# A change to a kernel

A Trainium2 kernel in raw Bass. Each change is traced through the code before it is run; then its result is given, and at the end why.

## The inputs

The reference program's inputs, by name, type and shape:

~~~text
x: float32 [32, 32, 256]
cond_2048: float32 [32, 256]
L0_cond_W_ih: float32 [256, 768]
L0_cond_W_hh: float32 [256, 768]
L0_cond_b_ih: float32 [768]
L0_cond_b_hh: float32 [768]
L0_ffn_w_router: float32 [256, 128]
L0_ffn_w_gate: float32 [256, 1024]
L0_ffn_w_up: float32 [256, 1024]
L0_ffn_w_down: float32 [128, 256]
L0_ffn_amplitudes: float32 [128, 8, 2]
L0_ffn_expert_scale: float32 [128]
L0_ffn_shared_w_gate: float32 [256, 256]
L0_ffn_shared_w_up: float32 [256, 256]
L0_ffn_shared_w_down: float32 [256, 256]
~~~

## The kernel

This version passes the check below. Parts that the changes do not touch are left out, as marked.

~~~python
from contextlib import ExitStack
import concourse.bass as bass
from concourse import mybir
F32 = mybir.dt.float32
F32R = mybir.dt.float32r
BF16 = mybir.dt.bfloat16
ALU = mybir.AluOpType
ACT = mybir.ActivationFunctionType
B, T, D = 32, 32, 256
P = 128
Q = 32
NJ = P // Q
FJ = D // NJ
KB = D // P
TC = P // B
NC = T // TC
E, K, I = 128, 8, 128
TOPK, EPS = 4, 1e-8
UW = 256
NU = K * I // UW + 1
NB = 3
LOWEST, HIGHEST = -3.0e38, 3.0e38
HN, R, Z, IN = 0, FJ, 2 * FJ, 3 * FJ
WARM = 16
SKEW = 2
EARLY = [4, 5, 6, 7, 10, 11, 14, 15, 18, 19, 22, 23, 26, 27, 30, 31]
EARLY_PAIRS = [[0], [1], [2], [3, 4], [5], [6, 7]]
TURN_PAIR = {1: 2, 2: 4, 3: 6}
KEEP_PAIR_SCALAR = {1: 2}
KEEP_PAIR_VECTOR = {2: 4, 3: 6}
HI_AT = [(0, 0), (0, 0), (0, 2), (2, 4), (4, 6), (6, 8), (8, 10)]
LO_VECTOR_AT = [[], [], [], [], [], [3], [5], [7]]
LO_POOL_AT = [[], [], [], [0], [1], [2], [4], [6], [8, 9]]
NE = len(EARLY)
def build(nc, x, cond, w_ih, w_hh, b_ih, b_hh, w_router, w_gate, w_up, w_down, amplitudes, expert_scale,
          sw_gate, sw_up, sw_down, out):
    with ExitStack() as ctx:
        def sb(name, shape, dt=F32):
            return ctx.enter_context(nc.sbuf_tensor(name, shape, dt))
        def bank(name):
            return ctx.enter_context(nc.psum_tensor(name, [P, 512], F32))
        def sem(name):
            return ctx.enter_context(nc.semaphore(name))
# ... lines 44 to 64 left out
        psum_k = sb("psum_k", [P, 1])
        prec = sb("prec", [P, 1])
        scale_e = sb("scale_e", [P, 1])
        mix = sb("mix", [P, K])
        xT = sb("xT", [P, NC, KB, TC * B])
        xtok = sb("xtok", [P, NC, D])
        h0 = sb("h0", [P, FJ])
        hT0 = sb("hT0", [P, FJ])
        hT = sb("hT", [P, 2, KB, TC, B])
        hThi = sb("hThi", [P, 3, KB, TC, B], F32R)
        hTlo = sb("hTlo", [P, 3, KB, TC, B], F32R)
        hhalf = sb("hhalf", [P, FJ])
        trz = sb("trz", [P, 2 * FJ])
        m = sb("m", [P, FJ])
        pre = sb("pre", [P, FJ])
        sc_mul = sb("sc_mul", [P, FJ, 2])
        sc_add = sb("sc_add", [P, FJ, 2])
        sc_out = sb("sc_out", [P, FJ, 2])
        th = sb("th", [P, 2, UW])
        p1 = sb("p1", [P, 2, UW])
# ... lines 85 to 104 left out
        dlo = sb("dlo", [P, 2, 3, P], F32R)
        ot = sb("ot", [P, 2, D])
        gates = [bank("gates0"), bank("gates1")]
        unit_bank = [bank(f"unit{n}") for n in range(NB)]
        route = bank("route")
        turned = bank("turned")
        down = bank("down")
        LOGITS, EMT, COEF = slice(0, 2 * E), slice(2 * E, 3 * E), slice(3 * E, 3 * E + K)
        last_turned, last_down = gates[1], gates[0]
        early_bank = unit_bank + [turned, down]
        scaled_up = qc[:, 0:2 * UW].rearrange("p (n c) -> p n c", n=2)
        ld_bias = sem("ld_bias")
        ld_wih = sem("ld_wih")
        ld_whh = sem("ld_whh")
        ld_h0 = sem("ld_h0")
        ld_xfirst = sem("ld_xfirst")
        ld_xrest = sem("ld_xrest")
        ld_mix = sem("ld_mix")
        ld_routed = [sem(f"ld_routed{pair}") for pair in range(2)]
        ld_shared = sem("ld_shared")
        ld_router = sem("ld_router")
        ld_down = sem("ld_down")
        zeroed = sem("zeroed")
        const_ready = sem("const_ready")
        omz_ready = sem("omz_ready")
        empty_ready = sem("empty_ready")
# ... lines 131 to 154 left out
        hhalf_ready = sem("hhalf_ready")
        hThi_ready = sem("hThi_ready")
        hTlo_ready = sem("hTlo_ready")
        logits_ready = sem("logits_ready")
        unit_ready = sem("unit_ready")
# ... lines 160 to 174 left out
        down_ready = sem("down_ready")
        out_ready = sem("out_ready")
        stored = [sem("stored0"), sem("stored1")]
        TOPK_STEPS = 7
        MIX_STEPS = 5
        PIECES = [(u, s) for u in range(NU) for s in range(KB)]
        LO_VECTOR = sum(LO_VECTOR_AT, [])
        LO_POOL = sum(LO_POOL_AT, [])
        LAST = NC - 1
        block = ctx.enter_context(nc.Block())
        def pairs(w):
            return w.rearrange("(p s) n -> p s n", s=KB)
        def natural(tile, columns):
            return tile[:, columns].rearrange("p (c s) -> p c s", s=KB)
        def by_block(tile, a):
            return tile[:, :, a].rearrange("p (s c) -> p c s", s=KB)
        def unit_order(p):
            return list(range(NU)) if p < NC - 1 else [NU - 1] + list(range(NU - 1))
        def load_x(queue, steps, c0, c1, loaded):
            for t in steps:
                queue.dma_start(xtok[Q * t:Q * (t + 1), c0:c1, :],
                                x.rearrange("b (c t) d -> t b c d", t=TC)[t, :, c0:c1]).then_inc(loaded, 16)
        def x_block(t, s):
            return xT[:, t // TC, s, B * (t % TC):B * (t % TC + 1)]
        def store_last(queue, steps):
            queue.wait_ge(out_ready, NC)
            for t in steps:
                queue.dma_start(out.rearrange("b (c t) d -> c t b d", t=TC)[LAST, t],
                                ot[Q * t:Q * (t + 1), LAST % 2, :]).then_inc(stored[LAST % 2], 16)
        @block.sync
        def _(sp):
            load_x(sp, range(0, 2), 0, 2, ld_xfirst)
            for s in range(KB):
                sp.dma_start(wih[:, s, :], pairs(w_ih)[:, s, :]).then_inc(ld_wih, 16)
            sp.dma_start(whh[:, :, 0:D], pairs(w_hh)[:, :, 2 * D:3 * D]).then_inc(ld_whh, 16)
            sp.dma_start(whh[:, :, D:3 * D], pairs(w_hh)[:, :, 0:2 * D]).then_inc(ld_whh, 16)
            load_x(sp, range(TC), 2, NC, ld_xrest)
            sp.dma_start(rraw[:, :, :], pairs(w_router)).then_inc(ld_router, 16)
            for pair in range(2):
                cols = slice(2 * UW * pair, 2 * UW * (pair + 1))
                for a, w in enumerate((w_gate, w_up)):
                    sp.dma_start(wraw[:, :, a, cols], pairs(w)[:, :, cols])\
                        .then_inc(ld_routed[pair], 16)
            for a, w in enumerate((sw_gate, sw_up)):
                sp.dma_start(wraw[:, :, a, K * I:K * I + 2 * I], pairs(w))\
                    .then_inc(ld_shared, 16)
            sp.dma_start(amp[:, :, :], amplitudes).then_inc(ld_mix, 16)
            sp.dma_start(scale_e[:, :], expert_scale.rearrange("(e o) -> e o", o=1)).then_inc(ld_mix, 16)
            sp.dma_start(draw[:, 0, :], w_down).then_inc(ld_down, 16)
            sp.dma_start(draw[:, 1:3, :], sw_down.rearrange("(s p) n -> p s n", p=P)).then_inc(ld_down, 16)
            def store(p):
                sp.wait_ge(out_ready, p + 1)
                sp.dma_start(out.rearrange("b (c t) d -> c t b d", t=TC)[p], ot[:, p % 2, :])\
                    .then_inc(stored[p % 2], 16)
            for p in range(LAST):
                store(p)
            store_last(sp, range(0, TC // 2))
            sp.wait_ge(stored[0], 16 * (NC // 2))
            sp.wait_ge(stored[1], 16 * (NC // 2 - 1) + 16 * TC)
        @block.gpsimd
        def _(pool):
            pool.wait_ge(zeroed, 2)
            pool.affine_select(out=pick4[:, :, :], in_=pick4[:, :, :], compare_op=ALU.not_equal, fill=1.0,
                               base=0, pattern=[[-1, NJ], [0, Q]], channel_multiplier=1).then_inc(const_ready, 1)
            pool.affine_select(out=ident[:, :], in_=ident[:, :], compare_op=ALU.not_equal, fill=1.0,
                               base=0, pattern=[[-1, P]], channel_multiplier=1).then_inc(const_ready, 1)
            pool.wait_ge(bias_ready, 1)
            pool.tensor_copy(early[:, :, HN:HN + FJ],
                             bias[:, HN:HN + FJ].rearrange("p (o c) -> p o c", o=1).to_broadcast([P, NE, FJ]))\
                .then_inc(early_hn, 1)
            def halves(t):
                c, k = t // TC, t % TC
                pool.wait_ge(hT_ready, t + 2)
                if k == 0 and c >= 3:
                    pool.wait_ge(unit_ready, NU * (c - 2))
                pool.tensor_copy(hThi[:, c % 3, :, k, :], hT[:, c % 2, :, k, :]).then_inc(hThi_ready, 1)
                pool.wait_ge(hThi_ready, t + 1)
                pool.tensor_tensor(hTlo[:, c % 3, :, k, :], hT[:, c % 2, :, k, :],
                                   hThi[:, c % 3, :, k, :].bitcast(F32), ALU.subtract).then_inc(hTlo_ready, 1)
            def scale_basis(p, part):
                if part == 0:
                    pool.wait_ge(coef_ready, p + 1)
                pool.wait_ge(q_ready, NU * p + 2 * (part + 1))
                ks, cols = slice(K // 2 * part, K // 2 * (part + 1)), slice(K // 2 * I * part, K // 2 * I * (part + 1))
                pool.tensor_tensor(qc[:, cols].rearrange("p (k i) -> p k i", i=I),
                                   q[:, p % 2, cols].rearrange("p (k i) -> p k i", i=I),
                                   coef[:, p % 2, ks].rearrange("p (k o) -> p k o", o=1).to_broadcast([P, K // 2, I]),
                                   ALU.mult).then_inc(pool_mix, 1)
            def add_basis(p):
                pool.wait_ge(pool_mix, MIX_STEPS * p + 2)
                pool.tensor_tensor(half[:, :], qc[:, 0:4 * I], qc[:, 4 * I:8 * I], ALU.add).then_inc(pool_mix, 1)
                pool.wait_ge(pool_mix, MIX_STEPS * p + 3)
                pool.tensor_tensor(quarter[:, :], half[:, 0:2 * I], half[:, 2 * I:4 * I], ALU.add)\
                    .then_inc(pool_mix, 1)
                pool.wait_ge(pool_mix, MIX_STEPS * p + 4)
                if p >= 1:
                    pool.wait_ge(turned_ready, p)
                pool.tensor_tensor(mixed[:, :], quarter[:, 0:I], quarter[:, I:2 * I], ALU.add)\
                    .then_inc(pool_mix, 1)
            def lo_piece(i):
                u, s = PIECES[i]
                cols = slice(UW * u, UW * (u + 1))
                pool.wait_ge(w_hi, i + 2)
                for a in range(2):
                    last = pool.tensor_tensor(wlo[:, s, a, cols], wraw[:, s, a, cols], whi[:, s, a, cols].bitcast(F32),
                                              ALU.subtract)
                last.then_inc(w_lo_pool, 1)
            def lo_down():
                pool.wait_ge(w_hi, len(PIECES) + 2)
                for a in range(3):
                    last = pool.tensor_tensor(dlo_w[:, a, :], draw[:, a, :], dhi_w[:, a, :].bitcast(F32), ALU.subtract)
                last.then_inc(w_lo_pool, 1)
            def mixing(f):
                p, k = f // TC, f % TC
                if p >= 0 and k == 3:
                    scale_basis(p, 0)
                if p >= 1 and k == 0:
                    scale_basis(p - 1, 1)
                    add_basis(p - 1)
            for c in range(NC):
                for k in range(TC):
                    t = TC * c + k
                    halves(t)
                    if t < len(LO_POOL_AT):
                        for i in LO_POOL_AT[t]:
                            lo_piece(i)
                    if t == TC + SKEW + 4:
# ... lines 302 to 307 left out
            scaled = q[:, LAST % 2, :]
            pool.wait_ge(q_ready, NU * LAST + 3)
            pool.tensor_tensor(half[:, 0:2 * I], scaled[:, 0:2 * I], scaled[:, 2 * I:4 * I], ALU.add)\
                .then_inc(tail_mix, 1)
            pool.wait_ge(tail_mix, 1)
            pool.wait_ge(q_ready, NU * LAST + 4)
            pool.tensor_tensor(quarter[:, :], half[:, 0:2 * I], scaled[:, 4 * I:6 * I], ALU.add).then_inc(tail_mix, 1)
        @block.scalar
        def _(act):
            for name, dst in ((b_ih, bi4), (b_hh, bh4)):
                act.dma_start(dst[:, :, :], name.rearrange("(g j c) -> j g c", g=3, j=NJ)).then_inc(ld_bias, 16)
            load_x(act, range(2, 4), 0, 2, ld_xfirst)
            act.dma_start(h0[:, :], cond.rearrange("b (j c) -> j b c", j=NJ)).then_inc(ld_h0, 16)
            def keep_bias():
                act.wait_ge(bias_raised, 1)
                act.activation(bias[:, :], down[:, 0:4 * FJ], ACT.Copy).then_inc(bias_ready, 1)
            def load_gates(t):
                if t == 2:
                    act.wait_ge(bias_ready, 1)
                if t == EARLY[0]:
                    act.wait_ge(early_hn, 1)
                if t in EARLY:
                    act.wait_ge(early_ready, EARLY.index(t) // 2 + 1)
                act.activation(gates[t % 2][:, 0:4 * FJ], early[:, EARLY.index(t), :] if t in EARLY else bias[:, :],
                               ACT.Copy).then_inc(gates_loaded, 1)
            def keep_x_pair(c):
                act.wait_ge(x_raised, c + 2)
                act.activation(xT[:, c:c + 2, :, :].rearrange("p c s n -> p (c s n)"), route[:, 0:4 * P], ACT.Copy)\
                    .then_inc(x_pair_turned, 1)
            def tanh_rz(t):
                act.wait_ge(gates_ready, t + 1)
                act.activation(trz[:, :], gates[t % 2][:, R:R + 2 * FJ], ACT.Tanh, scale=0.5).then_inc(rz_ready, 1)
                act.wait_ge(rz_ready, t + 1)
                act.activation(by_block(sc_mul, 1), natural(trz, slice(FJ, 2 * FJ)), ACT.Copy, bias=0.5, scale=-0.5)\
                    .then_inc(omz_ready, 1)
            def tanh_n(t):
                act.wait_ge(pre_ready, t + 1)
                act.activation(by_block(sc_add, 0), natural(pre, slice(0, FJ)), ACT.Tanh).then_inc(n_ready, 1)
            def hi_router():
                act.wait_ge(ld_router, 16)
                act.activation(wrouter[:, :, 0, :], rraw[:, :, :], ACT.Copy).then_inc(w_hi, 1)
            def hi_pieces(first, end):
                for u, s in PIECES[first:end]:
                    cols = slice(UW * u, UW * (u + 1))
                    act.wait_ge(ld_routed[u // 2] if u < NU - 1 else ld_shared, 16 * 2)
                    act.activation(whi[:, s, :, cols], wraw[:, s, :, cols], ACT.Copy).then_inc(w_hi, 1)
            def hi_down():
                act.wait_ge(ld_down, 32)
                act.activation(dhi_w[:, :, :], draw[:, :, :], ACT.Copy).then_inc(w_hi, 1)
            def tanh_gate(n):
                act.wait_ge(unit_ready, n + 1)
                if n >= 2:
                    act.wait_ge(p1_ready, n - 1)
                act.activation(th[:, n % 2, :], unit_bank[n % NB][:, 0:UW], ACT.Tanh, scale=0.5)\
                    .then_inc(th_ready, 1)
            def softmax_exp(p):
                act.wait_ge(topk_step, TOPK_STEPS * p + 3)
                act.activation(ex[:, :], lx[:, 0:E], ACT.Exp, bias=negmax[:, :], accum_out=exsum[:, :])\
                    .then_inc(ex_ready, 1)
            def copy_emT(p):
                act.wait_ge(emT_turned, p + 1)
                act.activation(emT[:, :], route[:, EMT], ACT.Copy).then_inc(emT_ready, 1)
            def scale_up(u):
                n = NU * LAST + 1 + u
                act.wait_ge(unit_ready, n + 1)
                if u == 0:
                    act.wait_ge(coef_ready, NC)
                    act.wait_ge(pool_mix, MIX_STEPS * (LAST - 1) + 3)
                if u >= 2:
                    act.wait_ge(q_ready, n - 1)
                for k in range(2):
                    last = act.activation(scaled_up[:, u % 2, I * k:I * (k + 1)],
                                          unit_bank[n % NB][:, UW + I * k:UW + I * (k + 1)], ACT.Copy,
                                          scale=coef[:, LAST % 2, 2 * u + k:2 * u + k + 1])
                last.then_inc(up_scaled, 1)
            def hi_turned(p, source, parts, step):
                act.wait_ge(turned_ready, step)
                if p >= 2:
                    act.wait_ge(down_ready, p - 1)
                act.activation(dhi[:, p % 2, parts, :], source[:, 0:3 * P].rearrange("p (a b) -> p a b", a=3)[:, parts],
                               ACT.Copy).then_inc(dhi_ready, 1)
            def prepare(t):
                if t + 2 < T:
                    load_gates(t + 2)
                if t == 1:
                    hi_router()
                if t in KEEP_PAIR_SCALAR:
                    keep_x_pair(KEEP_PAIR_SCALAR[t])
                if t < len(HI_AT):
                    hi_pieces(*HI_AT[t])
# ... lines 398 to 417 left out
            keep_bias()
            for c in range(NC):
                for k in range(TC):
                    t = TC * c + k
# ... lines 422 to 430 left out
            copy_emT(LAST)
            for u in range(NU - 1):
                scale_up(u)
                tanh_gate(NU * LAST + 1 + u)
                if u == 0:
                    hi_turned(LAST, last_turned, slice(1, 3), LAST)
                if u == 1:
                    hi_turned(LAST - 1, turned, slice(0, 3), LAST + 1)
            hi_turned(LAST, last_turned, slice(0, 1), LAST + 2)
            store_last(act, range(TC // 2, TC))
        @block.tensor
        def _(pe):
            def spread_bias(dst):
                for j in range(NJ):
                    last = pe.matmul(dst[Q * j:Q * (j + 1), 0:4 * FJ], pick4[:, j, :], bsum[:, :],
                                     start=True, stop=True, skip_group_check=True)
                return last
            def turn_x(c, dst, half):
                pe.wait_ge(ld_xfirst if c < 2 else ld_xrest, 16 * TC)
                for s in range(KB):
                    last = pe.transpose(dst[:, 2 * P * half + P * s:2 * P * half + P * (s + 1)],
                                        xtok[:, c, :].rearrange("p (f s) -> p s f", s=KB)[:, s, :], ident[:, :])
                last.then_inc(x_raised, 1)
            def wait_x(t):
                c = t // TC
                if c < 2:
                    pe.wait_ge(x_turned, c + 1)
                elif c < 4:
                    pe.wait_ge(x_pair_turned, 1)
                else:
                    pe.wait_ge(x_turned, c // 2 + 1)
            def x_part(t):
                g = gates[t % 2]
                if t < 2 or t % TC == 0 or t - 1 in EARLY:
                    wait_x(t)
                if t >= 2:
                    pe.wait_ge(gates_loaded, t - 1)
                if t == 0:
                    pe.wait_ge(ld_wih, 32)
                for s in range(KB):
                    for j in range(NJ):
                        pe.matmul(g[Q * j:Q * (j + 1), R:4 * FJ], x_block(t, s),
                                  wih[:, s, :].rearrange("p (g j c) -> p j g c", g=3, j=NJ)[:, j],
                                  start=False, stop=False, skip_group_check=True)
            def early_x_pair(n):
                dst = early_bank[n % len(early_bank)]
                if n == 0:
                    pe.wait_ge(bias_ready, 1)
                if n >= len(early_bank):
                    pe.wait_ge(early_ready, n - len(early_bank) + 1)
                for a, t in enumerate(EARLY[2 * n:2 * n + 2]):
                    wait_x(t)
                    for s in range(KB):
                        for j in range(NJ):
                            last = pe.matmul(dst[Q * j:Q * (j + 1), 4 * FJ * a + R:4 * FJ * (a + 1)], x_block(t, s),
                                             wih[:, s, :].rearrange("p (g j c) -> p j g c", g=3, j=NJ)[:, j],
                                             start=(s == 0), stop=(s == KB - 1), skip_group_check=True)
                last.then_inc(early_raised, 1)
            def turn_x_pair(c):
                wait_x(TC * (c - 1))
                turn_x(c, route, 0)
                turn_x(c + 1, route, 1)
            def h_part(t):
                pe.wait_ge(hT_ready, t + 1)
# ... lines 495 to 499 left out
                for s in range(KB):
                    for j in range(NJ):
                        st = hT0[:, B * s:B * (s + 1)] if t == 0 else hT[:, (t - 1) // TC % 2, s, (t - 1) % TC, :]
                        last = pe.matmul(g[Q * j:Q * (j + 1), HN:HN + 3 * FJ], st,
                                         whh[:, s, :].rearrange("p (g j c) -> p j g c", g=3, j=NJ)[:, j],
                                         start=False, stop=(s == KB - 1), skip_group_check=True)
                last.then_inc(gates_ready, 1)
            def three(dst, p, cols, blocks):
                for s in blocks:
                    for n, (st, w) in enumerate(((hThi, whi), (hThi, wlo), (hTlo, whi))):
                        last = pe.matmul(dst, st[:, p % 3, s, :, :].rearrange("p t b -> p (t b)"), w[:, s, :, cols],
                                         start=(s == 0 and n == 0), stop=(s == KB - 1 and n == 2))
                return last
            def logits(p):
                pe.wait_ge(hThi_ready, TC * (p + 1))
                if p == 0:
                    pe.wait_ge(w_lo, 1)
                else:
                    pe.wait_ge(coef_ready, p)
                for s in range(KB):
                    pe.matmul(route[:, LOGITS], hThi[:, p % 3, s, :, :].rearrange("p t b -> p (t b)"),
                              wrouter[:, s, :, :].rearrange("p a e -> p (a e)"),
                              start=(s == 0), stop=False, skip_group_check=True)
                pe.wait_ge(hTlo_ready, TC * (p + 1))
                for s in range(KB):
                    last = pe.matmul(route[:, 0:E], hTlo[:, p % 3, s, :, :].rearrange("p t b -> p (t b)"),
                                     wrouter[:, s, 0, :], start=False, stop=(s == KB - 1), skip_group_check=True)
                last.then_inc(logits_ready, 1)
            def unit(n, blocks):
                p = n // NU
                u = unit_order(p)[n % NU]
                if p == 0:
                    for s in blocks:
                        i = PIECES.index((u, s))
                        if i in LO_VECTOR:
                            pe.wait_ge(w_lo, LO_VECTOR.index(i) + 2)
                        else:
                            pe.wait_ge(w_lo_pool, LO_POOL.index(i) + 1)
                if n >= NB and 0 in blocks:
                    pe.wait_ge(q_ready, n - NB + 1)
                last = three(unit_bank[n % NB][:, :].rearrange("p (g n) -> p g n", g=2), p,
                             slice(UW * u, UW * (u + 1)), blocks)
                if KB - 1 in blocks:
                    last.then_inc(unit_ready, 1)
            def turn_em(p):
                pe.wait_ge(topk_step, TOPK_STEPS * p + 5)
                pe.transpose(route[:, EMT], em[:, :], ident[:, :]).then_inc(emT_turned, 1)
            def coefficients(p):
                if p == 0:
                    pe.wait_ge(mix_step, 6)
                pe.wait_ge(emT_ready, p + 1)
                pe.matmul(route[:, COEF], emT[:, :], mix[:, :], start=True, stop=True).then_inc(coef_psum, 1)
            def turn_hidden(p):
                pe.wait_ge(q_ready, NU * (p + 1))
                pe.wait_ge(pool_mix, MIX_STEPS * (p + 1))
                if p >= 1:
                    pe.wait_ge(dlo_ready, p)
                pe.transpose(turned[:, 0:P], mixed[:, :], ident[:, :])
                pe.transpose(turned[:, P:2 * P], shared[:, p % 2, 0:P], ident[:, :])
                pe.transpose(turned[:, 2 * P:3 * P], shared[:, p % 2, P:2 * P], ident[:, :]).then_inc(turned_ready, 1)
            def project(p):
                if p == 0:
                    pe.wait_ge(w_lo_pool, len(LO_POOL) + 1)
                pe.wait_ge(dlo_ready, p + 1)
                if p >= 1:
                    pe.wait_ge(out_ready, p)
                for a in range(3):
                    for n, (st, w) in enumerate(((dhi, dhi_w), (dhi, dlo_w), (dlo, dhi_w))):
                        last = pe.matmul(down[:, 0:D], st[:, p % 2, a, :], w[:, a, :],
                                         start=(a == 0 and n == 0), stop=(a == 2 and n == 2))
                last.then_inc(down_ready, 1)
            def last_shared_turned():
                pe.wait_ge(q_ready, NU * LAST + 1)
                for a in range(1, 3):
                    last = pe.transpose(last_turned[:, P * a:P * (a + 1)], shared[:, LAST % 2, P * (a - 1):P * a],
                                        ident[:, :])
                last.then_inc(turned_ready, 1)
            def last_shared_projected():
                pe.wait_ge(dlo_last, 1)
                for a in range(1, 3):
                    for n, (st, w) in enumerate(((dhi, dhi_w), (dhi, dlo_w), (dlo, dhi_w))):
                        pe.matmul(last_down[:, 0:D], st[:, LAST % 2, a, :], w[:, a, :],
                                  start=(a == 1 and n == 0), stop=False, skip_group_check=True)
            def last_mixed_turned():
                pe.wait_ge(tail_mix, 2)
                for n, part in enumerate((quarter[:, 0:I], quarter[:, I:2 * I], q[:, LAST % 2, 6 * I:7 * I],
                                          q[:, LAST % 2, 7 * I:8 * I])):
                    if n == 2:
                        pe.wait_ge(q_ready, NU * NC)
                    last = pe.matmul(last_turned[:, 0:P], part, ident[:, :], start=(n == 0), stop=(n == 3))
                last.then_inc(turned_ready, 1)
            def last_mixed_projected():
                pe.wait_ge(dhi_ready, LAST + 2)
                for n, (st, w) in enumerate(((dhi, dhi_w), (dhi, dlo_w), (dlo, dhi_w))):
                    if n == 2:
                        pe.wait_ge(dlo_last, 2)
                    last = pe.matmul(last_down[:, 0:D], st[:, LAST % 2, 0, :], w[:, 0, :],
                                     start=False, stop=(n == 2), skip_group_check=True)
                last.then_inc(down_ready, 1)
            def prepare(t):
                if t < len(EARLY_PAIRS):
                    for n in EARLY_PAIRS[t]:
                        early_x_pair(n)
                if t in TURN_PAIR:
                    turn_x_pair(TURN_PAIR[t])
            def filler(f):
                p, k = f // TC, f % TC
# ... lines 607 to 627 left out
            def keep_warm(count):
                for _ in range(count):
                    pe.matmul(turned[:, 0:2 * P], empty[:, 0:P], empty[:, :], start=True, stop=True)
# ... lines 631 to 633 left out
            pe.wait_ge(bias_step, 3)
            for dst in (down, gates[0], gates[1]):
                last = spread_bias(dst)
                if dst is down:
                    last.then_inc(bias_raised, 1)
            turn_x(0, route, 0)
            turn_x(1, unit_bank[2], 0)
            keep_warm(3)
            x_part(0)
            x_part(1)
            for c in range(NC):
                for k in range(TC):
                    t = TC * c + k
                    h_part(t)
                    if 1 <= t < T - 1 and t + 1 not in EARLY:
                        x_part(t + 1)
                    prepare(t)
                    filler(t - TC - SKEW)
            for f in range(T - TC - SKEW, TC * LAST):
                filler(f)
# ... lines 654 to 670 left out
        def _(dve):
# ... lines 672 to 677 left out
            dve.wait_ge(ld_bias, 32)
            dve.tensor_copy(bsum[:, HN:HN + FJ], bh4[:, 2, :]).then_inc(bias_step, 1)
            dve.tensor_tensor(bsum[:, R:R + 2 * FJ].rearrange("j (g c) -> j g c", g=2),
                              bi4[:, 0:2, :], bh4[:, 0:2, :], ALU.add).then_inc(bias_step, 1)
            dve.tensor_copy(bsum[:, IN:IN + FJ], bi4[:, 2, :]).then_inc(bias_step, 1)
            dve.wait_ge(bias_step, 3)
            dve.wait_ge(zeroed, 5)
            def keep_x(c):
                dve.wait_ge(x_raised, c + 1)
                dve.tensor_copy(xT[:, c, :, :].rearrange("p s n -> p (s n)"), (route, unit_bank[2])[c][:, 0:2 * P])\
                    .then_inc(x_turned, 1)
            def keep_x_pair(c):
                dve.wait_ge(x_raised, c + 2)
                dve.tensor_copy(xT[:, c:c + 2, :, :].rearrange("p c s n -> p (c s n)"), route[:, 0:4 * P])\
                    .then_inc(x_turned, 1)
            def keep_early(n):
                dve.wait_ge(early_raised, n + 1)
                if n == 0:
                    dve.wait_ge(bias_ready, 1)
                dve.tensor_tensor(early[:, 2 * n:2 * n + 2, R:4 * FJ],
                                  early_bank[n % len(early_bank)][:, :].rearrange("p (a c) -> p a c", a=2)[:, :, R:4 * FJ],
                                  bias[:, R:4 * FJ].rearrange("p (o c) -> p o c", o=1).to_broadcast([P, 2, 3 * FJ]),
                                  ALU.add).then_inc(early_ready, 1)
            keep_x(0)
            keep_x(1)
            dve.wait_ge(ld_h0, 16)
            dve.transpose(hT0[:, :].rearrange("p (s b) -> p s b", s=KB), h0[:, :].rearrange("p (c s) -> p s c", s=KB)).then_inc(hT_ready, 1)
            dve.tensor_scalar(hhalf[:, :], h0[:, :], 0.5, None, ALU.mult).then_inc(hhalf_ready, 1)
            def gru_step(t):
                c, k = t // TC, t % TC
                g = gates[t % 2]
                dve.wait_ge(rz_ready, t + 1)
                dve.scalar_tensor_tensor(out=m[:, :], in0=trz[:, 0:FJ], scalar=1.0, in1=g[:, HN:HN + FJ],
                                         op0=ALU.add, op1=ALU.mult).then_inc(m_ready, 1)
                dve.wait_ge(m_ready, t + 1)
                dve.scalar_tensor_tensor(out=pre[:, :], in0=m[:, :], scalar=0.5, in1=g[:, IN:IN + FJ],
                                         op0=ALU.mult, op1=ALU.add).then_inc(pre_ready, 1)
                dve.wait_ge(hhalf_ready, t + 1)
                dve.scalar_tensor_tensor(out=by_block(sc_add, 1), in0=natural(trz, slice(FJ, 2 * FJ)), scalar=1.0,
                                         in1=natural(hhalf, slice(0, FJ)),
                                         op0=ALU.add, op1=ALU.mult).then_inc(blend_ready, 1)
                dve.wait_ge(blend_ready, t + 1)
                dve.wait_ge(n_ready, t + 1)
                dve.tensor_tensor_scan(sc_out[:, :, :].rearrange("p f a -> p (f a)"),
                                       sc_mul[:, :, :].rearrange("p f a -> p (f a)"),
                                       sc_add[:, :, :].rearrange("p f a -> p (f a)"),
                                       0.0, ALU.mult, ALU.add).then_inc(h_ready, 1)
                dve.wait_ge(h_ready, t + 1)
                if k == 0 and c >= 2:
                    dve.wait_ge(hTlo_ready, TC * (c - 1))
                dve.transpose(hT[:, c % 2, :, k, :], sc_out[:, :, 1]).then_inc(hT_ready, 1)
                dve.tensor_scalar(natural(hhalf, slice(0, FJ)), by_block(sc_out, 1), 0.5, None, ALU.mult).then_inc(hhalf_ready, 1)
            def lo_router():
                dve.wait_ge(w_hi, 1)
                dve.tensor_tensor(wrouter[:, :, 1, :], rraw[:, :, :],
                                  wrouter[:, :, 0, :].bitcast(F32), ALU.subtract).then_inc(w_lo, 1)
            def lo_piece(i):
                u, s = PIECES[i]
                cols = slice(UW * u, UW * (u + 1))
                dve.wait_ge(w_hi, i + 2)
                dve.tensor_tensor(wlo[:, s, :, cols], wraw[:, s, :, cols], whi[:, s, :, cols].bitcast(F32),
                                  ALU.subtract).then_inc(w_lo, 1)
            def mixing_table(step):
                if step == 0:
                    dve.wait_ge(ld_mix, 32)
                else:
                    dve.wait_ge(mix_step, step)
                if step == 0:
# ... lines 746 to 757 left out
            def gated_p1(n):
                dve.wait_ge(th_ready, n + 1)
                if n >= 2:
                    dve.wait_ge(q_ready, n - 1)
                dve.scalar_tensor_tensor(out=p1[:, n % 2, :], in0=th[:, n % 2, :], scalar=1.0,
                                         in1=unit_bank[n % NB][:, 0:UW], op0=ALU.add, op1=ALU.mult)\
                    .then_inc(p1_ready, 1)
            def gated_q(n):
                p = n // NU
                u = unit_order(p)[n % NU]
                dve.wait_ge(p1_ready, n + 1)
                if n % NU == 0 and p >= 2:
                    dve.wait_ge(pool_mix, MIX_STEPS * (p - 2) + 2)
                dst = q[:, p % 2, UW * u:UW * (u + 1)] if u < NU - 1 else shared[:, p % 2, :]
                dve.scalar_tensor_tensor(out=dst, in0=p1[:, n % 2, :], scalar=0.5, in1=unit_bank[n % NB][:, UW:2 * UW],
                                         op0=ALU.mult, op1=ALU.mult).then_inc(q_ready, 1)
            def scaled_q(u):
                n = NU * LAST + 1 + u
                dve.wait_ge(p1_ready, n + 1)
                dve.wait_ge(up_scaled, u + 1)
                dve.tensor_tensor(q[:, LAST % 2, UW * u:UW * (u + 1)], p1[:, n % 2, :], scaled_up[:, u % 2, :],
                                  ALU.mult).then_inc(q_ready, 1)
            def copy_logits(p):
                dve.wait_ge(logits_ready, p + 1)
                dve.tensor_reduce(lx[:, 0:E], route[:, LOGITS].rearrange("p (a e) -> p e a", a=2), mybir.AxisListType.X,
                                  ALU.add).then_inc(lx_ready, 1)
            def topk_max(p):
                dve.wait_ge(lx_ready, p + 1)
                dve.max(v8[:, :], lx[:, 0:E]).then_inc(topk_step, 1)
            def topk_keys(p):
                dve.wait_ge(topk_step, TOPK_STEPS * p + 1)
                dve.tensor_scalar(negmax[:, :], v8[:, 0:1], -1.0, None, ALU.mult).then_inc(topk_step, 1)
                dve.tensor_copy(keys[:, 0:TOPK], v8[:, 0:TOPK]).then_inc(topk_step, 1)
            def topk_mark(p):
                dve.wait_ge(topk_step, TOPK_STEPS * p + 3)
                dve.match_replace(out=marked[:, :], in_to_replace=keys[:, :], in_values=lx[:, :],
                                  imm_value=HIGHEST).then_inc(topk_step, 1)
            def topk_em(p):
                dve.wait_ge(topk_step, TOPK_STEPS * p + 4)
                dve.wait_ge(ex_ready, p + 1)
                dve.scalar_tensor_tensor(out=em[:, :], in0=marked[:, 0:E], scalar=HIGHEST, in1=ex[:, :],
                                         op0=ALU.is_equal, op1=ALU.mult, accum_out=sum4[:, :]).then_inc(topk_step, 1)
            def topk_den(p):
                dve.wait_ge(topk_step, TOPK_STEPS * p + 5)
                dve.scalar_tensor_tensor(out=den[:, :], in0=exsum[:, :], scalar=EPS, in1=sum4[:, :],
                                         op0=ALU.mult, op1=ALU.add).then_inc(topk_step, 1)
            def topk_rec(p):
                dve.wait_ge(topk_step, TOPK_STEPS * p + 6)
                dve.reciprocal(rec[:, :], den[:, :]).then_inc(topk_step, 1)
            def scale_coefficients(p):
                dve.wait_ge(topk_step, TOPK_STEPS * (p + 1))
                dve.wait_ge(coef_psum, p + 1)
                dve.tensor_scalar(coef[:, p % 2, :], route[:, COEF], rec[:, :], 0.5 if p == LAST else 1.0,
                                  ALU.mult, ALU.mult).then_inc(coef_ready, 1)
            def lo_turned(p, source, parts, step):
                dve.wait_ge(dhi_ready, step)
                dve.tensor_tensor(dlo[:, p % 2, parts, :],
                                  source[:, 0:3 * P].rearrange("p (a b) -> p a b", a=3)[:, parts],
                                  dhi[:, p % 2, parts, :].bitcast(F32), ALU.subtract)\
                    .then_inc(dlo_ready if p < LAST else dlo_last, 1)
            def residual(p, source):
                dve.wait_ge(down_ready, p + 1)
                dve.wait_ge(ld_xfirst if p < 2 else ld_xrest, 16 * TC)
                if p >= 2:
                    dve.wait_ge(stored[p % 2], 16 * (p // 2))
                dve.tensor_tensor(ot[:, p % 2, :], source[:, 0:D], xtok[:, p, :], ALU.add).then_inc(out_ready, 1)
            def prepare(t):
                if t < len(EARLY_PAIRS):
                    for n in EARLY_PAIRS[t]:
                        keep_early(n)
                if t in KEEP_PAIR_VECTOR:
                    keep_x_pair(KEEP_PAIR_VECTOR[t])
                if t == 2:
                    lo_router()
                if t < len(LO_VECTOR_AT):
                    for i in LO_VECTOR_AT[t]:
                        lo_piece(i)
            def slot(f):
# ... lines 836 to 908 left out
_INS = ['x', 'cond_2048', 'L0_cond_W_ih', 'L0_cond_W_hh', 'L0_cond_b_ih', 'L0_cond_b_hh', 'L0_ffn_w_router',
        'L0_ffn_w_gate', 'L0_ffn_w_up', 'L0_ffn_w_down', 'L0_ffn_amplitudes', 'L0_ffn_expert_scale',
        'L0_ffn_shared_w_gate', 'L0_ffn_shared_w_up', 'L0_ffn_shared_w_down']
_OUT = ((B, T, D), 'float32')
def kernel(**inputs):
# ... lines 914 to 919 left out
    for name in _INS:
        a = _np.ascontiguousarray(inputs[name])
        arrays[f"in_{name}_dram"] = a
        args.append(nc.dram_tensor(f"in_{name}_dram", a.shape, _mybir.dt.from_np(a.dtype), kind="ExternalInput").ap())
    shape, dtype = _OUT
    out = nc.dram_tensor("out_0_dram", shape, _mybir.dt.from_np(_np.dtype(dtype)), kind="ExternalOutput").ap()
# ... lines 926 to 929 left out
~~~

## The check

Each version is built for the chip and then run in the instruction-level simulator with its race detector on. The run must end, and the outputs must be finite and agree with the reference within bounds. A version can fail by a data race, a semaphore race, a deadlock, NaN or inf, wrong values, a read of memory that it has not written, or a refusal by the build. The simulator fills memory that was never written with NaN and refuses most reads of bytes that still belong to an earlier tile.

## Change 1, to the kernel above

~~~diff
--- before.py
+++ after.py
@@ -24,13 +24,13 @@
 WARM = 16
 SKEW = 2
 EARLY = [4, 5, 6, 7, 10, 11, 14, 15, 18, 19, 22, 23, 26, 27, 30, 31]
-EARLY_PAIRS = [[0], [1], [2], [3, 4], [5], [6, 7]]
-TURN_PAIR = {1: 2, 2: 4, 3: 6}
-KEEP_PAIR_SCALAR = {1: 2}
+EARLY_PAIRS = [[1], [2], [3], [4, 5], [6], [7]]
+TURN_PAIR = {0: 2, 2: 4, 3: 6}
+KEEP_PAIR_SCALAR = {0: 2}
 KEEP_PAIR_VECTOR = {2: 4, 3: 6}
 HI_AT = [(0, 0), (0, 0), (0, 2), (2, 4), (4, 6), (6, 8), (8, 10)]
-LO_VECTOR_AT = [[], [], [], [], [], [3], [5], [7]]
-LO_POOL_AT = [[], [], [], [0], [1], [2], [4], [6], [8, 9]]
+LO_VECTOR_AT = [[], [], [], [], [3], [], [7], [9]]
+LO_POOL_AT = [[], [], [0], [1], [2], [4], [5, 6], [8]]
 NE = len(EARLY)
 def build(nc, x, cond, w_ih, w_hh, b_ih, b_hh, w_router, w_gate, w_up, w_down, amplitudes, expert_scale,
           sw_gate, sw_up, sw_down, out):
@@ -71,8 +71,8 @@
         h0 = sb("h0", [P, FJ])
         hT0 = sb("hT0", [P, FJ])
         hT = sb("hT", [P, 2, KB, TC, B])
-        hThi = sb("hThi", [P, 3, KB, TC, B], F32R)
-        hTlo = sb("hTlo", [P, 3, KB, TC, B], F32R)
+        hThi = sb("hThi", [P, 3, KB, B, TC], F32R)
+        hTlo = sb("hTlo", [P, 3, KB, B, TC], F32R)
         hhalf = sb("hhalf", [P, FJ])
         trz = sb("trz", [P, 2 * FJ])
         m = sb("m", [P, FJ])
@@ -117,8 +117,7 @@
         ld_wih = sem("ld_wih")
         ld_whh = sem("ld_whh")
         ld_h0 = sem("ld_h0")
-        ld_xfirst = sem("ld_xfirst")
-        ld_xrest = sem("ld_xrest")
+        ld_x = [sem(f"ld_x{pair}") for pair in range(NC // 2)]
         ld_mix = sem("ld_mix")
         ld_routed = [sem(f"ld_routed{pair}") for pair in range(2)]
         ld_shared = sem("ld_shared")
@@ -190,25 +189,19 @@
             return tile[:, :, a].rearrange("p (s c) -> p c s", s=KB)
         def unit_order(p):
             return list(range(NU)) if p < NC - 1 else [NU - 1] + list(range(NU - 1))
-        def load_x(queue, steps, c0, c1, loaded):
-            for t in steps:
-                queue.dma_start(xtok[Q * t:Q * (t + 1), c0:c1, :],
-                                x.rearrange("b (c t) d -> t b c d", t=TC)[t, :, c0:c1]).then_inc(loaded, 16)
+        def load_x(queue, c0, c1):
+            for c in range(c0, c1):
+                queue.dma_start(xtok[:, c, :], x.rearrange("b (c t) d -> b c t d", t=TC)[:, c]).then_inc(ld_x[c // 2], 16)
         def x_block(t, s):
             return xT[:, t // TC, s, B * (t % TC):B * (t % TC + 1)]
-        def store_last(queue, steps):
-            queue.wait_ge(out_ready, NC)
-            for t in steps:
-                queue.dma_start(out.rearrange("b (c t) d -> c t b d", t=TC)[LAST, t],
-                                ot[Q * t:Q * (t + 1), LAST % 2, :]).then_inc(stored[LAST % 2], 16)
         @block.sync
         def _(sp):
-            load_x(sp, range(0, 2), 0, 2, ld_xfirst)
+            load_x(sp, 0, 1)
             for s in range(KB):
                 sp.dma_start(wih[:, s, :], pairs(w_ih)[:, s, :]).then_inc(ld_wih, 16)
             sp.dma_start(whh[:, :, 0:D], pairs(w_hh)[:, :, 2 * D:3 * D]).then_inc(ld_whh, 16)
             sp.dma_start(whh[:, :, D:3 * D], pairs(w_hh)[:, :, 0:2 * D]).then_inc(ld_whh, 16)
-            load_x(sp, range(TC), 2, NC, ld_xrest)
+            load_x(sp, 2, NC)
             sp.dma_start(rraw[:, :, :], pairs(w_router)).then_inc(ld_router, 16)
             for pair in range(2):
                 cols = slice(2 * UW * pair, 2 * UW * (pair + 1))
@@ -224,13 +217,12 @@
             sp.dma_start(draw[:, 1:3, :], sw_down.rearrange("(s p) n -> p s n", p=P)).then_inc(ld_down, 16)
             def store(p):
                 sp.wait_ge(out_ready, p + 1)
-                sp.dma_start(out.rearrange("b (c t) d -> c t b d", t=TC)[p], ot[:, p % 2, :])\
+                sp.dma_start(out.rearrange("b (c t) d -> c b t d", t=TC)[p], ot[:, p % 2, :])\
                     .then_inc(stored[p % 2], 16)
-            for p in range(LAST):
+            for p in range(NC):
                 store(p)
-            store_last(sp, range(0, TC // 2))
-            sp.wait_ge(stored[0], 16 * (NC // 2))
-            sp.wait_ge(stored[1], 16 * (NC // 2 - 1) + 16 * TC)
+            for parity in range(2):
+                sp.wait_ge(stored[parity], 16 * (NC // 2))
         @block.gpsimd
         def _(pool):
             pool.wait_ge(zeroed, 2)
@@ -247,10 +239,10 @@
                 pool.wait_ge(hT_ready, t + 2)
                 if k == 0 and c >= 3:
                     pool.wait_ge(unit_ready, NU * (c - 2))
-                pool.tensor_copy(hThi[:, c % 3, :, k, :], hT[:, c % 2, :, k, :]).then_inc(hThi_ready, 1)
+                pool.tensor_copy(hThi[:, c % 3, :, :, k], hT[:, c % 2, :, k, :]).then_inc(hThi_ready, 1)
                 pool.wait_ge(hThi_ready, t + 1)
-                pool.tensor_tensor(hTlo[:, c % 3, :, k, :], hT[:, c % 2, :, k, :],
-                                   hThi[:, c % 3, :, k, :].bitcast(F32), ALU.subtract).then_inc(hTlo_ready, 1)
+                pool.tensor_tensor(hTlo[:, c % 3, :, :, k], hT[:, c % 2, :, k, :],
+                                   hThi[:, c % 3, :, :, k].bitcast(F32), ALU.subtract).then_inc(hTlo_ready, 1)
             def scale_basis(p, part):
                 if part == 0:
                     pool.wait_ge(coef_ready, p + 1)
@@ -314,9 +306,9 @@
             pool.tensor_tensor(quarter[:, :], half[:, 0:2 * I], scaled[:, 4 * I:6 * I], ALU.add).then_inc(tail_mix, 1)
         @block.scalar
         def _(act):
+            load_x(act, 1, 2)
             for name, dst in ((b_ih, bi4), (b_hh, bh4)):
                 act.dma_start(dst[:, :, :], name.rearrange("(g j c) -> j g c", g=3, j=NJ)).then_inc(ld_bias, 16)
-            load_x(act, range(2, 4), 0, 2, ld_xfirst)
             act.dma_start(h0[:, :], cond.rearrange("b (j c) -> j b c", j=NJ)).then_inc(ld_h0, 16)
             def keep_bias():
                 act.wait_ge(bias_raised, 1)
@@ -332,7 +324,8 @@
                                ACT.Copy).then_inc(gates_loaded, 1)
             def keep_x_pair(c):
                 act.wait_ge(x_raised, c + 2)
-                act.activation(xT[:, c:c + 2, :, :].rearrange("p c s n -> p (c s n)"), route[:, 0:4 * P], ACT.Copy)\
+                act.activation(xT[:, c:c + 2, :, :].rearrange("p c s (t b) -> p (c s) t b", t=TC),
+                               route[:, 0:4 * P].rearrange("p (a b t) -> p a t b", a=2 * KB, t=TC), ACT.Copy)\
                     .then_inc(x_pair_turned, 1)
             def tanh_rz(t):
                 act.wait_ge(gates_ready, t + 1)
@@ -437,7 +430,6 @@
                 if u == 1:
                     hi_turned(LAST - 1, turned, slice(0, 3), LAST + 1)
             hi_turned(LAST, last_turned, slice(0, 1), LAST + 2)
-            store_last(act, range(TC // 2, TC))
         @block.tensor
         def _(pe):
             def spread_bias(dst):
@@ -446,7 +438,7 @@
                                      start=True, stop=True, skip_group_check=True)
                 return last
             def turn_x(c, dst, half):
-                pe.wait_ge(ld_xfirst if c < 2 else ld_xrest, 16 * TC)
+                pe.wait_ge(ld_x[c // 2], 32)
                 for s in range(KB):
                     last = pe.transpose(dst[:, 2 * P * half + P * s:2 * P * half + P * (s + 1)],
                                         xtok[:, c, :].rearrange("p (f s) -> p s f", s=KB)[:, s, :], ident[:, :])
@@ -507,7 +499,7 @@
             def three(dst, p, cols, blocks):
                 for s in blocks:
                     for n, (st, w) in enumerate(((hThi, whi), (hThi, wlo), (hTlo, whi))):
-                        last = pe.matmul(dst, st[:, p % 3, s, :, :].rearrange("p t b -> p (t b)"), w[:, s, :, cols],
+                        last = pe.matmul(dst, st[:, p % 3, s, :, :].rearrange("p b t -> p (b t)"), w[:, s, :, cols],
                                          start=(s == 0 and n == 0), stop=(s == KB - 1 and n == 2))
                 return last
             def logits(p):
@@ -517,12 +509,12 @@
                 else:
                     pe.wait_ge(coef_ready, p)
                 for s in range(KB):
-                    pe.matmul(route[:, LOGITS], hThi[:, p % 3, s, :, :].rearrange("p t b -> p (t b)"),
+                    pe.matmul(route[:, LOGITS], hThi[:, p % 3, s, :, :].rearrange("p b t -> p (b t)"),
                               wrouter[:, s, :, :].rearrange("p a e -> p (a e)"),
                               start=(s == 0), stop=False, skip_group_check=True)
                 pe.wait_ge(hTlo_ready, TC * (p + 1))
                 for s in range(KB):
-                    last = pe.matmul(route[:, 0:E], hTlo[:, p % 3, s, :, :].rearrange("p t b -> p (t b)"),
+                    last = pe.matmul(route[:, 0:E], hTlo[:, p % 3, s, :, :].rearrange("p b t -> p (b t)"),
                                      wrouter[:, s, 0, :], start=False, stop=(s == KB - 1), skip_group_check=True)
                 last.then_inc(logits_ready, 1)
             def unit(n, blocks):
@@ -641,6 +633,7 @@
             keep_warm(3)
             x_part(0)
             x_part(1)
+            early_x_pair(0)
             for c in range(NC):
                 for k in range(TC):
                     t = TC * c + k
@@ -684,11 +677,13 @@
             dve.wait_ge(zeroed, 5)
             def keep_x(c):
                 dve.wait_ge(x_raised, c + 1)
-                dve.tensor_copy(xT[:, c, :, :].rearrange("p s n -> p (s n)"), (route, unit_bank[2])[c][:, 0:2 * P])\
+                dve.tensor_copy(xT[:, c, :, :].rearrange("p s (t b) -> p s t b", t=TC),
+                                (route, unit_bank[2])[c][:, 0:2 * P].rearrange("p (s b t) -> p s t b", s=KB, t=TC))\
                     .then_inc(x_turned, 1)
             def keep_x_pair(c):
                 dve.wait_ge(x_raised, c + 2)
-                dve.tensor_copy(xT[:, c:c + 2, :, :].rearrange("p c s n -> p (c s n)"), route[:, 0:4 * P])\
+                dve.tensor_copy(xT[:, c:c + 2, :, :].rearrange("p c s (t b) -> p (c s) t b", t=TC),
+                                route[:, 0:4 * P].rearrange("p (a b t) -> p a t b", a=2 * KB, t=TC))\
                     .then_inc(x_turned, 1)
             def keep_early(n):
                 dve.wait_ge(early_raised, n + 1)
@@ -703,6 +698,7 @@
             dve.wait_ge(ld_h0, 16)
             dve.transpose(hT0[:, :].rearrange("p (s b) -> p s b", s=KB), h0[:, :].rearrange("p (c s) -> p s c", s=KB)).then_inc(hT_ready, 1)
             dve.tensor_scalar(hhalf[:, :], h0[:, :], 0.5, None, ALU.mult).then_inc(hhalf_ready, 1)
+            keep_early(0)
             def gru_step(t):
                 c, k = t // TC, t % TC
                 g = gates[t % 2]
@@ -817,7 +813,7 @@
                     .then_inc(dlo_ready if p < LAST else dlo_last, 1)
             def residual(p, source):
                 dve.wait_ge(down_ready, p + 1)
-                dve.wait_ge(ld_xfirst if p < 2 else ld_xrest, 16 * TC)
+                dve.wait_ge(ld_x[p // 2], 32)
                 if p >= 2:
                     dve.wait_ge(stored[p % 2], 16 * (p // 2))
                 dve.tensor_tensor(ot[:, p % 2, :], source[:, 0:D], xtok[:, p, :], ALU.add).then_inc(out_ready, 1)
~~~

### Trace

1. Hunks in order.
- Schedule tables: `EARLY_PAIRS`, `TURN_PAIR`, `KEEP_PAIR_SCALAR`, `LO_VECTOR_AT`, `LO_POOL_AT` move work between steps (banks unit0..2, turned, down, route; `w_lo`, `w_lo_pool`).
- `hThi`, `hTlo`: last axes become `B, TC`, same bytes.
- Semaphores: `ld_xfirst`, `ld_xrest` become `ld_x[0..3]`.
- `load_x`: one DMA per chunk, token rows b-major; `store_last` removed.
- sync: x chunks 0 and 2..7; stores for all p; final waits 64 and 64.
- Pool `halves`: writes index `[:, c % 3, :, :, k]`.
- scalar: x chunk 1 is loaded first; `keep_x_pair` permutes; last store removed.
- PE: `turn_x` wait, new rearrange names, `early_x_pair(0)` before the loop.
- vector: `keep_x`, `keep_x_pair` permute, `keep_early(0)` before the loop, `residual` waits `ld_x`.

2. x loads. For chunk c the source is `x[b, 4c+t, :]` as [32, 4, 256], and the destination is `xtok[:, c, :]` as [128, 256]. The element counts agree (32768), and flat order puts (b, t) on partition 4b+t. Is a 3-D side against a 2-D side refused? The earlier `store` pairs a [4, 32, 256] DRAM side with `ot` [128, 256] and builds, so unequal rank is accepted there. The SBUF side steps partitions only in dim 0, as the Trainium skill's DMA rules demand.

3. `ld_x` counts. `ld_x[0]`: sync c=0 and scalar c=1 give 32. `ld_x[1]`: c=2,3; `[2]`: 4,5; `[3]`: 6,7, each 32. Can 32 be met early by partial increments? Each semaphore receives exactly two DMAs of 16, so 32 needs both complete. `turn_x` and `residual` both wait for 32.

4. Turn and permutation. A transpose gives columns (b t) in `route[:, 128s + 4b + t]`. `keep_x` reads `(s b t)` with s=2, t=4, so b=32, as `p s t b`, and writes `xT` `(t b)`: column 32t+b. `x_block(t, s)` reads columns 32(t%4).., which is right. For pairs, `c:c+2` with s merges to four blocks of stride 128. `route` holds 256·half+128s, so a=2c'+s on both sides. Shapes are [128,4,4,32] on both: three free dims, 4-byte PSUM reads, SBUF writes. This is legal for vector and scalar.

5. hThi. For t=0, slot 0, k=0: `hT[:, 0, :, 0, :]` is [128,2,32], and `hThi[:, 0, :, :, 0]` is [128,2,32] with step 4 in the last dim. The subtraction reads the same positions after `hThi_ready` t+1. For t=31, slot 7%3=1, k=3. The four k together fill all 128 columns. PE flattens `b t` contiguously, giving row 4b+t. Every PE reader in the print uses the new names. `logits(p)` waits `hThi_ready` and `hTlo_ready` at 4(p+1), so no half-filled slot is read there. Slot reuse at c=3 still waits `unit_ready` 5(c-2). No remaining `p t b` reader is printed.

6. Row order downstream. Logits, mixes, transposes and `down` carry row 4b+t. `residual` adds `xtok[:, p, :]` with the same row. The store writes `out "c b t d"[p]`, again (b, t). h0 and the recurrence use b on 32 rows and do not involve this order. The values agree.

7. Stores. Even p: 0,2,4,6 give `stored[0]` 64; odd p give `stored[1]` 64. The final waits are 16·4 each. `residual(p)` waits 16(p//2): p=7 needs 48 from stores 1,3,5. Store 7 cannot precede it, since it waits `out_ready` 8. The removed scalar stores have no remaining count.

8. Early pair 0. PE order is `turn_x(0)`, `turn_x(1)`, warm, x_part(0), x_part(1), `early_x_pair(0)`: it waits `bias_ready` 1 and `x_turned` 2, then writes unit0. `bias_ready` comes from scalar `keep_bias` before its loop, fed by the earlier `bias_raised`. `x_turned` 2 comes from vector before `keep_early(0)`. Vector raises `hT_ready` to 1 before `keep_early(0)`, and that waits `early_raised` 1, which PE gives before `h_part(0)`. There is no cycle. Could `early` be written by Pool too? Pool writes HN columns; vector writes R onward, which is disjoint.

9. Pairs 1 to 7. PE prepare(0): n=1 in unit1, then chunks 2,3 into route after `x_turned` 2, so vector's read of route is finished. `x_raised` reaches 4. Scalar prepare(0) waits 4 and raises `x_pair_turned`. prepare(1): n=2 (steps 10,11, c=2) waits `x_pair_turned`; its bank unit2 was read by `keep_x(1)`, closed by `x_turned` 2 already met. prepare(2): n=3 in turned, then chunks 4,5 after `x_pair_turned`; vector waits 6 and raises `x_turned` 3. prepare(3): n=4 in down, whose bias read was closed by `bias_ready`; n=5 in unit0 waits `early_ready` 1; chunks 6,7 after `x_turned` 3; vector order is keep_early(4), (5), then x pair with `x_raised` 8. prepare(4): n=6 waits `x_turned` 4 and `early_ready` 2. prepare(5): n=7 waits `early_ready` 3. Scalar's load for step 4 at prepare(2) needs `early_hn` 1, which Pool raises after `bias_ready` 1, and `early_ready` 1. All waits point backward.

10. lo pieces. Pool: 0,1,2,4,5,6,8; vector: 3,7,9. All ten are covered, and the pool count is still seven, so `project`'s 8 still means `lo_down`. Needs: pool t=2 piece 0 wants `w_hi` 2, given at scalar t=2. Pool t=6 pieces 5,6 want 7 and 8, given at scalar t=5. Vector t=4 piece 3 wants 5 (scalar t=3), t=6 piece 7 wants 9 (t=5), t=7 piece 9 wants 11 (t=6). No unit becomes ready at a later step than before: unit 2 needed pool t=6 already, and unit 4 now needs t=7 rather than 8.

11. Does moving piece 5 off vector lose the order of unit2? Unit 2 overwrites unit2, last read by `keep_early(7)` in vector prepare(5). Before, `w_lo` for piece 5 covered that read. Now `w_lo_pool` 5 comes from pool t=6, after `halves(6)` waited `hT_ready` 8. That is raised by gru_step(6), after vector prepare(5) in vector's strict FIFO. Unit 1 writes bank unit1 no earlier than t=6, so it too follows `h_part(6)`, `hT_ready` 7, from gru_step(5), which vector issues after `keep_early(6)` in prepare(4). Unit 0 at t=6 follows `h_part(6)`, `hT_ready` 7, from gru_step(5), after `keep_early(5)` in prepare(3). Route for logits(0) is safe after `x_turned` 4.

12. Left-out lines of filler, h_part and slot could hold further warm matmuls on turned or uses of old names; the print does not settle it. The new strided accesses are otherwise covered.

13. Forecast: no fault is found. The riskiest new access is unit 2's write of unit2 over the last early read; `pool.wait_ge(hT_ready, t + 2)` ahead of piece 5 closes it. The permuted rows agree from load to store. A pass is expected.

Verdict before the run: it passes the check (chance of passing: 88 in 100).

### Result

The version passed the check. It also gave the right result on a Trainium2 chip.

## Why change 1 passed

A near version deadlocked:

~~~text
DeadlockException: Deadlock detected!
simulate(): machine quiescent with 60 timeline(s) still parked — deadlock:
  core 0 I-112: parked on SemWait { wait: SyncWait { sync_type: semaphore, id: 139, ant_name: Some("hT_ready"), wait_mode: sem_ge_imm, wait_value: Some(4), wait_reg: None }, receive_overhead_ns: 35 }
  core 0 I-2049: parked on SemWait { wait: SyncWait { sync_type: semaphore, id: 125, ant_name: Some("early_raised"), wait_mode: sem_ge_imm, wait_value: Some(3), wait_reg: None }, receive_overhead_ns: 7 }
[cut]
~~~

From that version to this one (the hunks that bear on the fault; 5 others are left out):

~~~diff
--- before.py
+++ after.py
@@ -26,6 +26,6 @@
 EARLY = [4, 5, 6, 7, 10, 11, 14, 15, 18, 19, 22, 23, 26, 27, 30, 31]
 EARLY_PAIRS = [[1], [2], [3], [4, 5], [6], [7]]
-TURN_PAIR = {1: 2, 2: 4, 3: 6}
-KEEP_PAIR_SCALAR = {1: 2}
+TURN_PAIR = {0: 2, 2: 4, 3: 6}
+KEEP_PAIR_SCALAR = {0: 2}
 KEEP_PAIR_VECTOR = {2: 4, 3: 6}
 HI_AT = [(0, 0), (0, 0), (0, 2), (2, 4), (4, 6), (6, 8), (8, 10)]
~~~

`early_x_pair` runs before `turn_x_pair` within each PE `prepare(t)`. `EARLY_PAIRS` now puts pair 2, steps 10 and 11 of chunk 2, at t = 1, and `wait_x` holds it on `pe.wait_ge(x_pair_turned, 1)`. That increment comes from scalar `keep_x_pair(2)`, which needs `x_raised` 4, given when chunks 2 and 3 are turned. `TURN_PAIR = {0: 2, 2: 4, 3: 6}` places those turns at t = 0, ahead of the wait; `KEEP_PAIR_SCALAR = {0: 2}` moves the copy along.

The near version had the same `EARLY_PAIRS` but turned chunks 2 and 3 at t = 1, behind pair 2 in PE's own program. PE would wait for `x_pair_turned`, scalar for `x_raised`, and the only producer stood behind PE's wait. The message fits: `early_raised` parked at 3 matches vector's `keep_early(2)`, and `hT_ready` parked at 4 matches Pool's `halves(2)`. The PE and scalar waits are in the cut part, so they are likely, not shown. The original kernel ran pair 2 at t = 2, after the turn at t = 1.

The rule, from the code: an engine cannot pass a wait whose producer depends on its own later instruction. Five other hunks between the two versions are not printed; the printed lines alone are enough to make this stop.

The trace in hindsight. The forecast was right. Step 9 decided it: it put the turn of chunks 2 and 3 in `prepare(0)` and pair 2's `x_pair_turned` wait in `prepare(1)`. The last step ranked the unit2 overwrite as riskiest; the order named in step 9 is what the near version broke.

Step 10 is false in "Pool t=6 pieces 5,6 want 7 and 8, given at scalar t=5": `w_hi` 7 is given at t = 4, since `HI_AT[4]` is (4, 6); only 8 comes at t = 5. The conclusion stands.

Steps 8, 9 and 11 rest on the scalar and vector loop order, and step 11 on unit placement in `filler`, all partly left out. The pass settles the doubts of step 12 for this version.

To carry over. When work is moved between per-step tables of an in-order engine, check within each step which call comes first, and follow every cross-engine wait back to its producer to see that it stands earlier in the waiting engine's own program.
